# A change to a kernel

A Trainium2 kernel in Tile for eight cores. Each change is traced through the code before it is run; then its result is given, and at the end why.

## The inputs

From the reference program:

~~~python
kernel_name = 'mk_adaln_ffn_d1_seqx_r2_a36507'
~~~

The reference program's inputs, by name, type and shape, before any split over the cores:

~~~text
x: bfloat16 [4, 1024, 1024]
fside_BxSxS_0: bfloat16 [4, 1024, 1024]
cond_512: bfloat16 [4, 256]
L0_cond_w: bfloat16 [1024]
L0_cond_u: bfloat16 [1024]
L0_ffn_weight: bfloat16 [1024, 1024]
L0_ffn_bias: bfloat16 [1024]
~~~

## The kernel

This version passes the check below.

~~~python
from contextlib import ExitStack
from concourse import mybir, bass
from concourse.libnrt import PhysicalAddress, logical_to_physical_core_id, get_dma_mask_from_physical
from concourse.masks import make_identity
AF = mybir.ActivationFunctionType
OP = mybir.AluOpType
AX = mybir.AxisListType
ET = mybir.EngineType
BF = mybir.dt.bfloat16
F32 = mybir.dt.float32
CORES = ("core_a", "core_b", "hbm")
NB = 4
ORDER = """
c1 kca0 kcb0 eka0 cpe ekva0 cw c2 ce cs ekb0 c3 sl0 c7 wred id0a0
euk0 id0b0 c6 cu sd0a0 ekvb0 wsg wd id10 eukve0 sl2 wpe1 sd0b0 wpe0 c4 sd10
wcp1 in00 kc1 wcp0 kc2 in10 ek1 sn00 c5 sn10 ent cde0 ekm1 aek2 ekv1 eukvo0
cdo0 wbc euk1 lne0 eukvo1 id01 xb01 rqe0 eukve1 id11 xb00 lno0 sd01 rqo0 xb11 cne0
nme0 ek2 ekv2 cno0 sd11 euk2 in01 nmo0 tabS in11 a2a0 id02 sn01 cde1 sig0 id12
cdo1 g00 sig2 in02 sn11 xb12 sig1 f0a0 sd02 g10 sig3 f1a0 sd12 f0b0 tabE xb13
o00 lne1 f1b0 xb02 rqe1 sn02 snd00 cne1 lno1 kc3 rqo1 cno1 xb03 nme1 in12 nmo1
aek3 eukve2 cde2 a2a1 sn12 lne2 cdo2 xb10 eukvo2 lno2 o10 cne2 ek3 g01 cno2 g11
snd10 rqe2 ekv3 f0a1 rqo2 id03 nme2 f0b1 nmo2 sl3 id13 a2a2 f1a1 o01 euk3 snd01
f1b1 sd03 sd13 g02 in03 in13 o11 g12 snd11 f0a2 sn03 cde3 eukve3 sn13 f0b2 lne3
rqe3 o02 cdo3 eukvo3 snd02 f1a2 lno3 rqo3 cne3 cno3 nme3 nmo3 f1b2 a2a3 o12 snd12
g03 g13 f0xa3 f0xb3 f0ya3 o0x3 f0yb3 snd0x3 f1xa3 o0y3 f1xb3 snd0y3 f1ya3 o1x3 f1yb3 snd1x3
o1y3 snd1y3
""".split()
ENGINE = """
sl0:S wred:V wsg:G eukve0:V sl2:S c4:G wcp1:S wcp0:S ekv1:V eukvo0:G eukvo1:V xb01:V
eukve1:G xb00:V xb11:G ekv2:G id02:V id12:G g00:V xb12:G g10:G xb13:G xb02:G xb03:G
eukve2:G xb10:G eukvo2:V g01:V g11:V ekv3:V id03:G sl3:S id13:G g02:G g12:V eukve3:G
eukvo3:V g03:V g13:V
"""
EUK = 'dass'
INJ_DVE = '23'
K4 = True
XPE = ''
LATE = '23'
E30 = 10686474581524.463
def input_shard_spec():
    return {
        "x": (None, CORES, None),
        "fside_BxSxS_0": (None, None, CORES),
        "L0_cond_w": (CORES,),
        "L0_cond_u": (CORES,),
        "L0_ffn_weight": (CORES, None),
    }
def kernel(tc, ins, outs):
    nc = tc.nc
    V, S, G, T, SP = nc.vector, nc.scalar, nc.gpsimd, nc.tensor, nc.sync
    x, kv, cond = ins["x"], ins["fside_BxSxS_0"], ins["cond_512"]
    w, u = ins["L0_cond_w"], ins["L0_cond_u"]
    wt, bias = ins["L0_ffn_weight"], ins["L0_ffn_bias"]
    out = outs[0]
    groups = [list(range(8))]
    with (
        tc.sbuf_pool(name="const", bufs=1) as cp,
        tc.sbuf_pool(name="work", bufs=2) as wp,
        tc.psum_pool(name="ptr", bufs=2) as ptr,
        tc.psum_pool(name="pu", bufs=2) as pu,
        tc.psum_pool(name="pf", bufs=2) as pf,
        tc.psum_pool(name="po", bufs=2) as po,
    ):
        wall = cp.tile([128, 8, 1024], BF, name="wall")
        arecv = [cp.tile([128, 8, 128], BF, name=f"arecv{b}") for b in range(NB)]
        pieces = [
            [(i * n, n) for i in range(1024 // n)] for n in (512, 512, 512, 256)
        ]
        orecv = [
            [cp.tile([128, 7, n], BF, name=f"orecv{b}_{lo}") for lo, n in pieces[b]] for b in range(NB)
        ]
        vts = [cp.tile([128, 2, n], BF, name=f"vt{i}") for i, n in enumerate((512, 512, 1024))]
        vt = [vts[0][:, :, :], vts[1][:, :, :], vts[2][:, :, 0:512], vts[2][:, :, 512:1024]]
        xt = [cp.tile([128, 8, 128], BF, name=f"xt{b}") for b in range(NB)]
        xrow = [cp.tile([128, 1024], BF, name=f"xrow{b}") for b in range(NB)]
        wsb = cp.tile([128, 1024], BF, name="wsb")
        condr = cp.tile([NB, 256], BF, name="condr")
        wu = cp.tile([128, 2], BF, name="wu")
        biasb = cp.tile([128, 1024], BF, name="biasb")
        def load_xrow(b):
            SP.dma_start(out=xrow[b][:], in_=x[b])
        with tc.manual_schedule(engines={ET.SP, ET.Activation}):
            for i, (lo, n) in enumerate(((0, 1), (1, 1), (2, 2))):
                SP.dma_start_transpose(out=vts[i][:], in_=kv[lo : lo + n].rearrange("b (m e) c -> (b m) (e c)", e=2))
            for b in range(NB):
                if str(b) not in XPE:
                    SP.dma_start_transpose(out=xt[b][:], in_=x[b])
            S.dma_start(out=condr[:], in_=cond[:, :])
            S.preload_act_table_set("natural_log_exp_and_others")
            S.dma_start(out=wu[:, 0:1], in_=w[:].rearrange("(c o) -> c o", o=1))
            S.dma_start(out=wu[:, 1:2], in_=u[:].rearrange("(c o) -> c o", o=1))
            S.dma_start(out=wsb[:], in_=wt[:, :])
            for b in map(int, XPE):
                load_xrow(b)
            SP.dma_start(out=biasb[:], in_=bias[:].rearrange("(o f) -> o f", o=1).broadcast_to([128, 1024]))
            for b in range(NB):
                if str(b) not in XPE + LATE:
                    load_xrow(b)
        pid = SP.partition_id()
        ident = cp.tile([128, 128], BF, name="ident")
        make_identity(nc, ident[:])
        def small(name, n=NB, p=128):
            return cp.tile([p, n], F32, name=name)
        ones, sums, sdiag = small("ones", 128, NB), small("sums", 1, NB), small("sdiag", NB, NB)
        tf, dec, dec2, fac, lnfac, cap, lnf, lna = (small(n) for n in ("tf", "dec", "dec2", "fac", "lnfac", "cap", "lnf", "lna"))
        half1, slackb, uf, eu, kcap, ew, e1, tiny, thirty, lnhalf, asum, al2 = (
            small(n, 1) for n in ("half1", "slackb", "uf", "eu", "kcap", "ew", "e1", "tiny", "thirty", "lnhalf", "asum", "al2")
        )
        diag = [cp.tile([128, 128], BF, name=f"diag{b}") for b in range(NB)]
        power = [ident, diag[0]] + [cp.tile([128, 128], BF, name=f"power{i}") for i in (2, 3) if K4]
        dec4 = small("dec4")
        sgn = cp.tile([128, 1024], BF, name="sgn")
        wdiag = cp.tile([128, 128], BF, name="wdiag")
        wmine = cp.tile([128, 1024], BF, name="wmine")
        dummy = cp.tile([128, 256], BF, name="dummy")
        xb = [[cp.tile([128, 512], F32, name=f"xb{b}{h}") for h in range(2)] for b in range(NB)]
        aek = {}
        for b in map(int, INJ_DVE):
            aek[b] = [cp.tile([128, 513], BF, name=f"aek{b}{e}") for e in range(2)]
            G.memset(aek[b][0][:, 512:513], 0.0)
            G.memset(aek[b][1][:, 0:1], 0.0)
        engine = {n: {"S": S, "V": V, "G": G}[e] for n, e in (p.split(":") for p in ENGINE.split())}
        st = [dict(v=vt[b]) for b in range(NB)]
        g = {}
        ops = {}
        with (
            tc.manual_schedule(engines={ET.Activation, ET.PE, ET.DVE, ET.Pool, ET.SP}),
            ExitStack() as stack,
        ):
            def ent():
                cc = g["cc"] = stack.enter_context(
                    tc.collective(
                        replica_groups=groups,
                        shared_outs=[wall[:]] + [t[:] for t in arecv] + [t[:] for ts in orecv for t in ts],
                        sems=1 + NB + sum(len(p) for p in pieces) + 3,
                    )
                )
                g["sw"], g["sa"], g["so"], g["loc"] = cc.sems[0], cc.sems[1 : 1 + NB], cc.sems[1 + NB : -3], cc.sems[-3:]
            sent = []
            def warm(n):
                ps = po.tile([128, 512], F32, name="pout")
                for _ in range(n):
                    T.matmul(ps[:, 0:256], dummy[:, 0:128], dummy[:], start=True, stop=True)
            def c1():
                V.tensor_reduce(sums[:], condr[:], AX.X, OP.add)
                V.tensor_scalar(sdiag[:], ident[0:NB, 0:NB], sums[:, 0:1], None, OP.mult)
            def cpe():
                g["pc"] = pu.tile([128, NB], F32, name="pc", tag="u")
                T.matmul(g["pc"][:], ones[:], sdiag[:], start=True, stop=True)
            def cw():
                S.activation(ew[:], wu[:, 0:1], AF.Exp)
                S.activation(e1[:], ew[:], AF.Exp, scale=-1.0, bias=lnhalf[:, 0:1])
            def c2():
                V.tensor_scalar(tf[:], g["pc"][:], -1.0, 80.0, OP.mult, OP.min)
            def ce():
                S.activation(tf[:], tf[:], AF.Exp)
            def c3():
                V.tensor_scalar(tf[:], tf[:], 1.0, None, OP.add)
                V.reciprocal(tf[:], tf[:])
                V.tensor_scalar(dec[:], tf[:], 1.0, e1[:, 0:1], OP.add, OP.mult)
                V.tensor_scalar(diag[0][:], ident[:], dec[:, 0:1], None, OP.mult)
                V.tensor_tensor(dec2[:], dec[:], dec[:], OP.mult)
                if K4:
                    V.tensor_scalar(power[2][:], ident[:], dec2[:, 0:1], None, OP.mult)
                    V.tensor_scalar(power[3][:], ident[:], dec2[:, 0:1], dec[:, 0:1], OP.mult, OP.mult)
                    V.tensor_tensor(dec4[:], dec2[:], dec2[:], OP.mult)
            def cs():
                V.tensor_copy(uf[:], wu[:, 1:2])
                V.tensor_scalar(slackb[:], uf[:], -1.0, 30.0, OP.mult, OP.add)
                V.tensor_scalar(kcap[:], slackb[:], 30.0, 88.0, OP.max, OP.min)
            def cu():
                S.activation(eu[:], uf[:], AF.Exp)
            def c4():
                eng = engine["c4"]
                eng.tensor_scalar(fac[:], tf[:], 0.2, 0.8, OP.mult, OP.add)
                eng.tensor_scalar(cap[:], fac[:], 1e8, None, OP.mult)
                for b in range(1, NB):
                    eng.tensor_scalar(diag[b][:], ident[:], dec[:, b : b + 1], None, OP.mult)
            def c7():
                S.activation(lnf[:], tf[:], AF.Ln, scale=0.5, bias=half1[:, 0:1])
            def c6():
                V.tensor_scalar(lna[:], lnf[:], ew[:, 0:1], None, OP.subtract)
            def c5():
                S.activation(lnfac[:], fac[:], AF.Ln)
            def wred():
                if engine["wred"] is S:
                    S.activation(wmine[:], wsb[:], AF.Abs, accum_out=asum[:, 0:1])
                else:
                    V.tensor_reduce(asum[:], wsb[:], AX.X, OP.add, apply_absolute_value=True)
            def wsg():
                engine["wsg"].tensor_scalar(sgn[:], wsb[:], 0.0, 0.5, OP.is_ge, OP.subtract)
            def wd():
                V.tensor_scalar(al2[:], asum[:], 2.0 / 1024.0, None, OP.mult)
                V.tensor_scalar(wdiag[:], ident[:], al2[:, 0:1], None, OP.mult)
            def wpe(h):
                g[h] = po.tile([128, 512], F32, name="pout")
                for i in range(4):
                    cb = h * 4 + i
                    T.matmul(g[h][:, i * 128 : (i + 1) * 128], sgn[:, cb * 128 : (cb + 1) * 128], wdiag[:], start=True, stop=True)
            def wcp(h):
                cols = slice(h * 512, (h + 1) * 512)
                if engine[f"wcp{h}"] is S:
                    S.activation(wmine[:, cols], g[h][:], AF.Copy)
                else:
                    V.tensor_copy(wmine[:, cols], g[h][:])
            def wbc():
                cc = g["cc"]
                inc = cc.remote_dma_broadcast_einops(wall[:], wmine[:], remote_sem=g["sw"], repeat="R p f -> S p R f")
                cc.wait_inc(g["sw"], inc, acquire=[wall[:]])
                for b in map(int, LATE):
                    G.memset(xrow[b][0:1, 0:1], 0.0)
                    load_xrow(b)
            def sig_t(b):
                pt = st[b]["sigt"] = ptr.tile([128, 8, 128], BF, name="pt")
                for j in range(8):
                    T.transpose(pt[:, j, :], xrow[b][:, j * 128 : (j + 1) * 128], ident[:])
            def sigmoid(b):
                S.activation(xt[b][:], st[b]["sigt"][:] if str(b) in XPE else xt[b][:], AF.Sigmoid)
            def kc0(h):
                kc = st[0][f"kc{h}"] = cp.tile([128, 2, 256], BF, name=f"kc0{h}")
                V.tensor_scalar(kc[:], vt[0][:, :, 256 * h : 256 * h + 256], 30.0, None, OP.min)
            def ek0(h):
                ek = st[0][f"ek{h}"] = cp.tile([128, 2, 256], BF, name=f"ek0{h}")
                S.activation(ek[:], st[0][f"kc{h}"][:], AF.Exp)
            def ekv0(h):
                if h == 0:
                    st[0]["ekv"] = wp.tile([128, 2, 512], BF, name="ekv")
                cols = slice(256 * h, 256 * h + 256)
                V.tensor_tensor(st[0]["ekv"][:, :, cols], st[0][f"ek{h}"][:], st[0]["v"][:, :, cols], OP.mult)
            def id00(h):
                ea, eb = st[0]["ek0"], st[0].get("ek1")
                up = st[0][f"ud0{h}"] = pu.tile([128, 512], F32, name="up", tag="u")
                cur = ea if h == 0 else eb
                T.matmul(up[:, 0:256], ident[:], cur[:, 0, :], start=True, stop=False)
                if h == 1:
                    T.matmul(up[:, 0:1], diag[0][:], ea[:, 1, 255:256], start=False, stop=False)
                T.matmul(up[:, 1:256], diag[0][:], cur[:, 1, 0:255], start=False, stop=True)
            def sd00(h):
                a2 = dec2[:, 0:1].broadcast_to([128, 256])
                if h == 0:
                    st[0]["rd0"] = wp.tile([128, 512], BF, name="rd0")
                res = st[0]["rd0"]
                cols = slice(256 * h, 256 * h + 256)
                V.tensor_tensor_scan(
                    res[:, cols], a2, st[0][f"ud0{h}"][:, 0:256], 0.0 if h == 0 else res[:, 255:256], OP.mult, OP.add
                )
            def id10():
                ea, eb = st[0]["ek0"], st[0]["ek1"]
                up = st[0]["ud1"] = pu.tile([128, 512], F32, name="up", tag="u")
                T.matmul(up[:, 0:256], ident[:], ea[:, 1, :], start=True, stop=False)
                T.matmul(up[:, 256:512], ident[:], eb[:, 1, :], start=False, stop=False)
                T.matmul(up[:, 0:255], diag[0][:], ea[:, 0, 1:256], start=False, stop=False)
                T.matmul(up[:, 255:511], diag[0][:], eb[:, 0, :], start=False, stop=True)
            def by4(t):
                return [t[:, r % 2, r // 2 :: 2] for r in range(4)]
            def mac(out_ap, i, src, start=False, stop=False):
                T.matmul(out_ap, power[i][:], src, start=start, stop=stop)
            def k4_id00(h):
                xs = by4(st[0][f"ek{h}"])
                up = st[0][f"ud0{h}"] = pu.tile([128, 512], F32, name="up", tag="u")
                mac(up[:, 0:128], 0, xs[0], start=True)
                if h == 1:
                    before = by4(st[0]["ek0"])
                    for i in (1, 2, 3):
                        mac(up[:, 0:1], i, before[4 - i][:, 127:128])
                for i in (1, 2, 3):
                    mac(up[:, 1:128], i, xs[4 - i][:, 0:127], stop=i == 3)
            def k4_sd00(h):
                if h == 0:
                    st[0]["rd0"] = wp.tile([128, 512], BF, name="rd0")
                res = st[0]["rd0"]
                V.tensor_tensor_scan(
                    res[:, 128 * h : 128 * h + 128],
                    dec4[:, 0:1].broadcast_to([128, 128]),
                    st[0][f"ud0{h}"][:, 0:128],
                    0.0 if h == 0 else res[:, 127:128],
                    OP.mult,
                    OP.add,
                )
            def k4_id10():
                xa, xc = by4(st[0]["ek0"]), by4(st[0]["ek1"])
                up = st[0]["ud1"] = pu.tile([128, 512], F32, name="up", tag="u")
                mac(up[:, 0:128], 0, xa[3], start=True)
                mac(up[:, 128:256], 0, xc[3])
                for i in (1, 2, 3):
                    mac(up[:, 0:127], i, xa[i - 1][:, 1:128])
                    mac(up[:, 127:255], i, xc[i - 1], stop=i == 3)
            def k4_inject(back):
                xs = by4(st[0]["ekv"])
                up = st[0][f"un{back}"] = pu.tile([128, 512], F32, name="up", tag="u")
                mac(up[:, 0:256], 0, xs[3 if back else 0], start=True)
                for i in (1, 2, 3):
                    if back:
                        mac(up[:, 0:255], i, xs[i - 1][:, 1:256], stop=i == 3)
                    else:
                        mac(up[:, 1:256], i, xs[4 - i][:, 0:255], stop=i == 3)
            def k4_scan(nm, back):
                res = st[0][f"r{nm}{back}"] = wp.tile([128, 512], BF, name=f"r{nm}{back}")
                step = -1 if back else 1
                V.tensor_tensor_scan(
                    res[:, 0:256][:, ::step],
                    dec4[:, 0:1].broadcast_to([128, 256]),
                    st[0][f"u{nm}{back}"][:, 0:256][:, ::step],
                    0.0,
                    OP.mult,
                    OP.add,
                )
            def k4_combine(nm, e):
                ctr = st[0]["euk"][:, e, :] if nm == "d" else st[0][f"eukv{e}"][:]
                ps = st[0][f"c{nm}{e}"] = pf.tile([128, 512], F32, name="ps", tag="f")
                mac(ps[:], 0, ctr, start=True)
                for r in (e, e + 2):
                    o = ps[:, r // 2 :: 2]
                    for i in (1, 2):
                        if nm == "n":
                            mac(o, abs(r - i), by4(st[0]["ekv"])[i])
                        else:
                            mac(o[:, 0:128], abs(r - i), by4(st[0]["ek0"])[i])
                            mac(o[:, 128:256], abs(r - i), by4(st[0]["ek1"])[i])
                    mac(o, r, st[0][f"r{nm}0"][:, 0:256])
                    mac(o, 3 - r, st[0][f"r{nm}1"][:, 0:256], stop=r == e + 2)
            def front_kc(b):
                st[b]["kc"] = wp.tile([128, 2, 512], BF, name="kc")
                V.tensor_scalar(st[b]["kc"][:], st[b]["v"][:], kcap[:, 0:1] if EUK[b] == "a" else 30.0, None, OP.min)
            def front_ek(b):
                st[b]["ek"] = st[b]["E"] = wp.tile([128, 2, 512], BF, name="E")
                S.activation(st[b]["ek"][:], st[b]["kc"][:], AF.Exp)
            def front_ekm(b):
                st[b]["ek"] = wp.tile([128, 2, 512], BF, name="ekm", bufs=1)
                V.tensor_scalar(st[b]["ek"][:], st[b]["E"][:], E30, None, OP.min)
            def front_aek(b):
                S.activation(aek[b][0][:, 0:512], st[b]["kc"][:, 0, :], AF.Exp, bias=lna[:, b : b + 1])
                S.activation(aek[b][1][:, 1:513], st[b]["kc"][:, 1, :], AF.Exp, bias=lna[:, b : b + 1])
            def front_ekv(b):
                st[b]["ekv"] = wp.tile([128, 2, 512], BF, name="ekv")
                engine[f"ekv{b}"].tensor_tensor(st[b]["ekv"][:], st[b]["ek"][:], st[b]["v"][:], OP.mult)
            def front_sl(b):
                st[b]["sl"] = wp.tile([128, 2, 512], F32, name="slack", bufs=1)
                if engine[f"sl{b}"] is V:
                    V.tensor_scalar(st[b]["sl"][:], st[b]["v"][:], uf[:, 0:1], 30.0, OP.add, OP.min)
                else:
                    S.activation(st[b]["sl"][:], st[b]["v"][:], AF.Relu, scale=-1.0, bias=slackb[:, 0:1])
            def front_euk(b):
                st[b]["euk"] = wp.tile([128, 2, 512], BF, name="euk")
                if EUK[b] == "a":
                    V.tensor_scalar(st[b]["euk"][:], st[b]["E"][:], eu[:, 0:1], E30, OP.mult, OP.min)
                elif engine[f"sl{b}"] is V:
                    S.activation(st[b]["euk"][:], st[b]["sl"][:], AF.Exp)
                else:
                    S.activation(st[b]["euk"][:], st[b]["sl"][:], AF.Exp, scale=-1.0, bias=thirty[:, 0:1])
            def front_eukv(b, e):
                st[b][f"eukv{e}"] = wp.tile([128, 512], BF, name=f"eukv{e}")
                engine[f"eukv{'eo'[e]}{b}"].tensor_tensor(st[b][f"eukv{e}"][:], st[b]["euk"][:, e, :], st[b]["v"][:, e, :], OP.mult)
            SRC = {"d": "ek", "n": "ekv"}
            def inject(b, nm, back):
                if b == 0 and (nm == "d" or K4):
                    return (k4_id10() if K4 else id10()) if nm == "d" else k4_inject(back)
                d, src = diag[b][:], st[b][SRC[nm]]
                if nm == "d" and b in aek:
                    up = st[b][f"u{nm}{back}"] = wp.tile([128, 512], BF, name=f"ub{back}")
                    eng = engine[f"id{back}{b}"]
                    if back:
                        eng.tensor_tensor(up[:], src[:, 1, :], aek[b][0][:, 1:513], OP.add)
                    else:
                        eng.tensor_tensor(up[:], src[:, 0, :], aek[b][1][:, 0:512], OP.add)
                    return
                up = pu.tile([128, 512], F32, name="up", tag="u")
                if not back:
                    T.matmul(up[:], ident[:], src[:, 0, :], start=True, stop=False)
                    T.matmul(up[:, 1:512], d, src[:, 1, 0:511], start=False, stop=True)
                else:
                    T.matmul(up[:], ident[:], src[:, 1, :], start=True, stop=False)
                    T.matmul(up[:, 0:511], d, src[:, 0, 1:512], start=False, stop=True)
                st[b][f"u{nm}{back}"] = up
            def scan(b, nm, back):
                if b == 0 and K4:
                    return k4_scan(nm, back)
                a2 = dec2[:, b : b + 1].broadcast_to([128, 512])
                up = st[b][f"u{nm}{back}"]
                res = wp.tile([128, 512], BF, name=f"r{nm}{back}")
                if not back:
                    V.tensor_tensor_scan(res[:], a2, up[:], 0.0, OP.mult, OP.add)
                else:
                    V.tensor_tensor_scan(res[:, ::-1], a2, up[:, ::-1], 0.0, OP.mult, OP.add)
                st[b][f"r{nm}{back}"] = res
            def combine(b, nm, e):
                if b == 0 and K4:
                    return k4_combine(nm, e)
                d = diag[b][:]
                ctr = st[b]["euk"][:, e, :] if nm == "d" else st[b][f"eukv{e}"][:]
                fe, bo = st[b][f"r{nm}0"], st[b][f"r{nm}1"]
                ps = pf.tile([128, 512], F32, name="ps", tag="f")
                T.matmul(ps[:], ident[:], ctr, start=True, stop=False)
                T.matmul(ps[:], d if e else ident[:], fe[:], start=False, stop=False)
                T.matmul(ps[:], ident[:] if e else d, bo[:], start=False, stop=True)
                st[b][f"c{nm}{e}"] = ps
            def ln(b, e):
                st[b][f"ln{e}"] = wp.tile([128, 512], F32, name=f"ln{e}", bufs=1)
                S.activation(st[b][f"ln{e}"][:], st[b][f"cd{e}"][:], AF.Ln, bias=tiny[:, 0:1])
            def rq(b, e):
                st[b][f"rq{e}"] = wp.tile([128, 512], BF, name=f"rq{e}")
                S.activation(st[b][f"rq{e}"][:], st[b][f"ln{e}"][:], AF.Exp, scale=-1.0, bias=lnfac[:, b : b + 1])
            def num(b, e):
                if "at" not in st[b]:
                    st[b]["at"] = wp.tile([128, 8, 128], BF, name="at")
                atv = st[b]["at"][:].rearrange("c s q -> c (s q)").rearrange("c (m e) -> c e m", e=2)
                V.scalar_tensor_tensor(atv[:, e, :], st[b][f"rq{e}"][:], cap[:, b : b + 1], st[b][f"cn{e}"][:], OP.min, OP.mult)
            def a2a(b):
                cc, sa = g["cc"], g["sa"]
                inc = cc.remote_dma_broadcast_einops(arecv[b][:], st[b]["at"][:], remote_sem=sa[b], rearrange="R p S q -> S p R q")
                cc.wait_inc(sa[b], inc, acquire=[arecv[b][:]])
            def xbias(b, h):
                cols = slice(h * 512, (h + 1) * 512)
                engine[f"xb{h}{b}"].tensor_tensor(xb[b][h][:], xrow[b][:, cols], biasb[:, cols], OP.add)
            def gate(b, h):
                st[b][f"am{h}"] = wp.tile([128, 4, 128], BF, name=f"am{h}")
                blk = slice(4 * h, 4 * h + 4)
                engine[f"g{h}{b}"].tensor_tensor(st[b][f"am{h}"][:], arecv[b][:, blk, :], xt[b][:, blk, :], OP.mult)
            def ffn(b, i, part):
                lo, n = pieces[b][i]
                if part == 0:
                    st[b][f"po{i}"] = po.tile([128, 512], F32, name="pout")
                for r in range(4 * part, 4 * part + 4):
                    T.matmul(
                        st[b][f"po{i}"][:, 0:n],
                        st[b][f"am{part}"][:, r % 4, :],
                        wall[:, lo // 128 : (lo + n) // 128, r * 128 : (r + 1) * 128],
                        start=r == 0,
                        stop=r == 7,
                    )
            def ffn_out(b, i):
                lo, n = pieces[b][i]
                h, c = lo // 512, lo % 512
                ob = st[b][f"ob{i}"] = cp.tile([128, n], BF, name=f"ob{b}_{i}")
                V.tensor_tensor(ob[:], st[b][f"po{i}"][:, 0:n], xb[b][h][:, c : c + n], OP.add)
            def send(b, i):
                lo, n = pieces[b][i]
                cc, so, loc = g["cc"], g["so"], g["loc"]
                k = len(sent)
                sem, ob, dst_t = so[sum(len(p) for p in pieces[:b]) + i], st[b][f"ob{i}"], orecv[b][i]
                for arm in tc.SwitchCoreId([ET.Pool], n=128):
                    rank = arm.logical % 8
                    base = arm.logical - rank
                    node = arm.node_id_4
                    if rank == 0:
                        inc = 0
                        for r in range(1, 8):
                            src = logical_to_physical_core_id(base + r, node)
                            inc += bin(get_dma_mask_from_physical(src, arm.pa.phys)).count("1")
                        cc.wait_entry_barrier(synchronizes=[])
                        cc.wait_inc(sem, inc, acquire=[dst_t[:]])
                    else:
                        dst = PhysicalAddress.from_phys(logical_to_physical_core_id(base, node), node_id=node)
                        mask = get_dma_mask_from_physical(arm.pa.phys, dst.phys)
                        if k >= 3:
                            settle(k - 3, mask)
                        cc.remote_dma(
                            dst_t[:, rank - 1, :],
                            ob[:],
                            remote_sem=sem,
                            pid=dst.pnc,
                            routing_id=dst.rid,
                            dma_engine_mask=mask,
                            local_sem=loc[k % 3],
                        )
                sent.append(ob)
                ov = out[b].rearrange("(r q) o -> q r o", q=128)[:, :, lo : lo + n]
                with tc.If(pid == 0):
                    SP.dma_start(out=ov[:, 0, :], in_=ob[:])
                    SP.dma_start(out=ov[:, 1:8, :], in_=dst_t[:])
            def settle(k, mask):
                g["cc"].wait_inc(g["loc"][k % 3], bin(mask).count("1"), block_collective=True)
            def settle_all():
                for arm in tc.SwitchCoreId([ET.Pool], n=128):
                    rank = arm.logical % 8
                    if rank:
                        dst = PhysicalAddress.from_phys(
                            logical_to_physical_core_id(arm.logical - rank, arm.node_id_4), node_id=arm.node_id_4
                        )
                        mask = get_dma_mask_from_physical(arm.pa.phys, dst.phys)
                        for k in range(len(sent) - 3, len(sent)):
                            settle(k, mask)
            for f in (c1, cpe, cw, c2, ce, c3, cs, cu, c4, c5, c6, c7, wred, wsg, wd, wbc, ent):
                ops[f.__name__] = f
            ops["tabS"] = lambda: S.preload_act_table_set("sigmoid_and_others")
            ops["tabE"] = lambda: S.preload_act_table_set("natural_log_exp_and_others")
            def add(name, f, *args):
                ops[name] = lambda: f(*args)
            for h in range(2):
                add(f"wpe{h}", wpe, h)
                add(f"wcp{h}", wcp, h)
                for nm, f in (("kc", kc0), ("ek", ek0), ("ekv", ekv0), ("id0", k4_id00 if K4 else id00), ("sd0", k4_sd00 if K4 else sd00)):
                    add(f"{nm}{'ab'[h]}0", f, h)
            for b in range(NB):
                for nm, f in (
                    ("kc", front_kc), ("ek", front_ek), ("ekv", front_ekv),
                    ("ekm", front_ekm), ("aek", front_aek), ("sl", front_sl), ("euk", front_euk), ("X", sig_t), ("sig", sigmoid), ("a2a", a2a),
                ):
                    add(f"{nm}{b}", f, b)
                for h in range(2):
                    e = "eo"[h]
                    for nm in "dn":
                        add(f"i{nm}{h}{b}", inject, b, nm, h)
                        add(f"s{nm}{h}{b}", scan, b, nm, h)
                        add(f"c{nm}{e}{b}", combine, b, nm, h)
                    for nm, f in (("eukv", front_eukv), ("ln", ln), ("rq", rq), ("nm", num)):
                        add(f"{nm}{e}{b}", f, b, h)
                    for nm, f in (("g", gate), ("xb", xbias)):
                        add(f"{nm}{h}{b}", f, b, h)
                    names = (f"{h}",) if b < 3 else (f"{h}x", f"{h}y")
                    for q, nm in enumerate(names):
                        add(f"o{nm}{b}", ffn_out, b, len(names) * h + q)
                        add(f"snd{nm}{b}", send, b, len(names) * h + q)
                        add(f"f{nm}a{b}", ffn, b, len(names) * h + q, 0)
                        add(f"f{nm}b{b}", ffn, b, len(names) * h + q, 1)
            V.memset(dummy[:], 0.0)
            V.memset(lnhalf[:], -0.6931471805599453)
            V.memset(tiny[:], 1e-19)
            V.memset(half1[:], 0.5)
            V.memset(thirty[:], 30.0)
            V.memset(ones[:], 1.0)
            warm(14)
            for name in ORDER:
                ops[name]()
            settle_all()
~~~

## The check

Each version is built for the chip and then run in the instruction-level simulator with its race detector on. The run must end, and the outputs must be finite and agree with the reference within bounds. A version can fail by a data race, a semaphore race, a deadlock, NaN or inf, wrong values, a read of memory that it has not written, or a refusal by the build. The simulator fills memory that was never written with NaN and refuses most reads of bytes that still belong to an earlier tile. Tile gives a tile its slot at its first write; tiles of one tag take their slots in the order in which the code first writes them, while other ready work may be reordered; a deadlock over slots is found when the kernel is built. The race detector takes semaphore waits and drains, with what follows from them, as order. Queue order serves between TensorE's matmuls and transposes, except in the row-tile case below; on another engine it does not order a compute instruction's write after an earlier compute instruction's read, whatever the distance. It also counts as data races, when nothing orders them, two engines on one PSUM bank and 32-partition quadrant, reads included; two matmuls from different row tiles of one tiling mode into one bank and quadrant; and two Pool instructions in which different Q7 cores both read or both write the same 16 partitions, the cores being counted from each operand's start partition. A wait on an engine's compute instruction covers its earlier compute instructions. Most reads of SBUF or PSUM bytes last written under another tensor's name are refused, padding included.

## Change 1, to the kernel above

~~~diff
--- before.py
+++ after.py
@@ -11,31 +11,32 @@
 CORES = ("core_a", "core_b", "hbm")
 NB = 4
 ORDER = """
-c1 kca0 kcb0 eka0 cpe ekva0 cw c2 ce cs ekb0 c3 sl0 c7 wred id0a0
-euk0 id0b0 c6 cu sd0a0 ekvb0 wsg wd id10 eukve0 sl2 wpe1 sd0b0 wpe0 c4 sd10
-wcp1 in00 kc1 wcp0 kc2 in10 ek1 sn00 c5 sn10 ent cde0 ekm1 aek2 ekv1 eukvo0
-cdo0 wbc euk1 lne0 eukvo1 id01 xb01 rqe0 eukve1 id11 xb00 lno0 sd01 rqo0 xb11 cne0
-nme0 ek2 ekv2 cno0 sd11 euk2 in01 nmo0 tabS in11 a2a0 id02 sn01 cde1 sig0 id12
-cdo1 g00 sig2 in02 sn11 xb12 sig1 f0a0 sd02 g10 sig3 f1a0 sd12 f0b0 tabE xb13
-o00 lne1 f1b0 xb02 rqe1 sn02 snd00 cne1 lno1 kc3 rqo1 cno1 xb03 nme1 in12 nmo1
-aek3 eukve2 cde2 a2a1 sn12 lne2 cdo2 xb10 eukvo2 lno2 o10 cne2 ek3 g01 cno2 g11
-snd10 rqe2 ekv3 f0a1 rqo2 id03 nme2 f0b1 nmo2 sl3 id13 a2a2 f1a1 o01 euk3 snd01
-f1b1 sd03 sd13 g02 in03 in13 o11 g12 snd11 f0a2 sn03 cde3 eukve3 sn13 f0b2 lne3
-rqe3 o02 cdo3 eukvo3 snd02 f1a2 lno3 rqo3 cne3 cno3 nme3 nmo3 f1b2 a2a3 o12 snd12
-g03 g13 f0xa3 f0xb3 f0ya3 o0x3 f0yb3 snd0x3 f1xa3 o0y3 f1xb3 snd0y3 f1ya3 o1x3 f1yb3 snd1x3
-o1y3 snd1y3
+c1 kca0 kcb0 eka0 cpe cw ekva0 c2 ce cs ekb0 c3 wred wsg c7 id0a0
+ekvb0 sl2 wd sl0 wpe0 sd0a0 wcp0 wpe1 euk0 id0b0 kc1 c4 kc2 id10 sd0b0 c5
+wcp1 ent sd10 cu in00 eukvo0 sn00 wbc X2 ek1 cde0 eukve0 ekm1 ek2 in10 euk1
+lne0 sn10 cdo0 rqe0 xb02 id01 sd01 lno0 cne0 rqo0 xb03 nme0 cno0 tabS ekv1 nmo0
+id11 sd11 X3 sig0 a2a0 in01 xb13 sig2 eukvo1 sn01 cde1 sig1 xb12 cdo1 g00 sig3
+g10 in11 xb10 eukve1 sn11 tabE f0a0 lne1 xb00 f0b0 lno1 c6 ekv2 o00 rqe1 cne1
+nme1 rqo1 snd00 cno1 nmo1 aek2 f1a0 xb01 kc3 a2a1 id02 aek3 f1b0 id12 sd02 g01
+in02 o10 ek3 in12 xb11 g11 sd12 snd10 euk2 f0a1 sn02 sl3 f0b1 eukvo2 o01 cde2
+euk3 eukve2 sn12 cdo2 lne2 snd01 rqe2 id03 f1a1 ekv3 sd03 lno2 cne2 rqo2 nme2 cno2
+nmo2 id13 f1b1 a2a2 sd13 in03 in13 eukvo3 o11 g12 cde3 snd11 g02 eukve3 cdo3 lne3
+rqe3 f0a2 sn03 lno3 rqo3 f0b2 sn13 o02 f1a2 snd02 cne3 cno3 nme3 nmo3 f1b2 a2a3
+o12 snd12 g03 g13 wm f0xa3 f0xb3 f0ya3 o0x3 f0yb3 snd0x3 f1xa3 o0y3 f1xb3 snd0y3 f1ya3
+o1x3 f1yb3 snd1x3 o1y3 snd1y3
 """.split()
 ENGINE = """
-sl0:S wred:V wsg:G eukve0:V sl2:S c4:G wcp1:S wcp0:S ekv1:V eukvo0:G eukvo1:V xb01:V
-eukve1:G xb00:V xb11:G ekv2:G id02:V id12:G g00:V xb12:G g10:G xb13:G xb02:G xb03:G
-eukve2:G xb10:G eukvo2:V g01:V g11:V ekv3:V id03:G sl3:S id13:G g02:G g12:V eukve3:G
-eukvo3:V g03:V g13:V
+wred:S wsg:V sl2:S sl0:V wcp0:S c4:G wcp1:S eukvo0:G eukve0:G xb02:G xb03:G ekv1:G
+xb13:V eukvo1:G xb12:G g00:V g10:V xb10:G eukve1:V xb00:V ekv2:G xb01:G id02:V id12:G
+g01:V xb11:G g11:V sl3:S eukvo2:G eukve2:G id03:V ekv3:G id13:G eukvo3:G g12:V g02:V
+eukve3:V g03:V g13:V
 """
 EUK = 'dass'
 INJ_DVE = '23'
-K4 = True
-XPE = ''
-LATE = '23'
+K4 = False
+XPE = '23'
+LATE = '1'
+WARM = 12
 E30 = 10686474581524.463
 def input_shard_spec():
     return {
@@ -137,8 +138,8 @@
                 )
                 g["sw"], g["sa"], g["so"], g["loc"] = cc.sems[0], cc.sems[1 : 1 + NB], cc.sems[1 + NB : -3], cc.sems[-3:]
             sent = []
-            def warm(n):
-                ps = po.tile([128, 512], F32, name="pout")
+            def warm(n, pool=po, **kw):
+                ps = pool.tile([128, 512], F32, **kw) if kw else pool.tile([128, 512], F32, name="pout")
                 for _ in range(n):
                     T.matmul(ps[:, 0:256], dummy[:, 0:128], dummy[:], start=True, stop=True)
             def c1():
@@ -207,9 +208,6 @@
                 cc = g["cc"]
                 inc = cc.remote_dma_broadcast_einops(wall[:], wmine[:], remote_sem=g["sw"], repeat="R p f -> S p R f")
                 cc.wait_inc(g["sw"], inc, acquire=[wall[:]])
-                for b in map(int, LATE):
-                    G.memset(xrow[b][0:1, 0:1], 0.0)
-                    load_xrow(b)
             def sig_t(b):
                 pt = st[b]["sigt"] = ptr.tile([128, 8, 128], BF, name="pt")
                 for j in range(8):
@@ -409,6 +407,10 @@
                 cc, sa = g["cc"], g["sa"]
                 inc = cc.remote_dma_broadcast_einops(arecv[b][:], st[b]["at"][:], remote_sem=sa[b], rearrange="R p S q -> S p R q")
                 cc.wait_inc(sa[b], inc, acquire=[arecv[b][:]])
+                if b == 0:
+                    for c in map(int, LATE):
+                        G.memset(xrow[c][0:1, 0:1], 0.0)
+                        load_xrow(c)
             def xbias(b, h):
                 cols = slice(h * 512, (h + 1) * 512)
                 engine[f"xb{h}{b}"].tensor_tensor(xb[b][h][:], xrow[b][:, cols], biasb[:, cols], OP.add)
@@ -482,6 +484,7 @@
                             settle(k, mask)
             for f in (c1, cpe, cw, c2, ce, c3, cs, cu, c4, c5, c6, c7, wred, wsg, wd, wbc, ent):
                 ops[f.__name__] = f
+            ops["wm"] = lambda: warm(WARM, pu, name="up", tag="u")
             ops["tabS"] = lambda: S.preload_act_table_set("sigmoid_and_others")
             ops["tabE"] = lambda: S.preload_act_table_set("natural_log_exp_and_others")
             def add(name, f, *args):
~~~

### Trace

1. Hunks in the diff's order.
   - `ORDER` is rewritten: every queue's issue order moves, and `X2`, `X3` and `wm` are added.
   - `ENGINE` is rewritten: `wred` moves to S, `wsg` to V, and several `eukv`, `xb`, `g`, `id`, `ekv` ops move between V and G. `sl0` stays V; `sl2` and `sl3` stay S.
   - `K4 = False`: batch 0 uses `id00`, `sd00`, `id10` and the general inject, scan and combine. `power` loses two tiles and `dec4` is not written.
   - `XPE = '23'`: `xt[2]`, `xt[3]` come from PE transposes in `ptr`. `LATE = '1'`: only `xrow[1]` loads late. `WARM = 12`.
   - `warm` takes a pool and keywords.
   - `wbc` loses the late loads; `a2a` gains them at `b == 0`.
   - `ops["wm"]` adds a warm-up in pool `pu`, tag `u`.

2. ORDER, pool `pu`, tag `u`, 2 slots. First writes run: `pc`, `id0a0`, `id0b0`, `id10`, `in00`, `in10`, `id01`, `id11`, `in01`, `in11`, `in02`, `in12`, `in03`, `in13`, `wm`. Each needs the tile two earlier released.
   - First trips: `id0b0` needs `pc` read (`c2`, earlier); `id10` needs `sd0a0`, earlier; `in00` needs `sd0b0`, earlier.
   - Middle trip: `in01` needs `sd01`, earlier.
   - Last: `in13` needs `sn12`, earlier; `wm` needs `sn03`, earlier. The tag is in order.

3. Pool `po`, 2 slots: start-up warm, `wpe0`, `wpe1`, then the ffn tiles. `f0a0` needs `wcp0` and `f1a0` needs `wcp1`, both earlier. `f0a1` needs `o00`, `f1a1` needs `o10`, `f0a2` needs `o01`. `f1ya3` needs `o0y3`, which stands before `f1xb3`. Pool `pf`: `cne0` needs `lne0`, `cno0` needs `lno0`, `cde1` needs `nme0`, and `cne3`, `cno3` need `lne3`, `lno3`. All come earlier in the list.

4. SBUF pool `wp`, two-slot tags. `kc`: `kc1`, `kc2`, `kc3`; the third needs `ek1`, earlier. `E`: `ek3` needs `ekm1` and `euk1`, both earlier. `ekv`: `ekv2` needs `in00` and `in10`; `ekv3` needs `in01` and `in11`; both hold.

5. Tags with an explicit `bufs=1`: `ekm` (only b = 1), `ln0`, `ln1`, and `slack`. The line is `st[b]["sl"] = wp.tile([128, 2, 512], F32, name="slack", bufs=1)`. The default tag is the name, so batches 0, 2 and 3 share one slot.
   - In the old list: `sl0`, `euk0`, `sl2`, `euk2`, `sl3`, `euk3`. Each reader stands before the next writer.
   - In the new list: `... id0a0 ekvb0 sl2 wd sl0 wpe0 sd0a0 wcp0 wpe1 euk0 ...`, then much later `snd10 euk2 f0a1 sn02 sl3`, then `euk3`.
   - So the first writes run `sl2`, `sl0`, `sl3`. Can `sl0` obtain the slot?

6. Following the slot. `sl2` is S: `S.activation(st[b]["sl"][:], st[b]["v"][:], AF.Relu, ...)` takes it for batch 2. Its only reader is `euk2`: `EUK[2]` is `'s'` and its engine is not V, so `S.activation(st[b]["euk"][:], st[b]["sl"][:], AF.Exp, scale=-1.0, ...)`. The slot is released after that.
   - `sl0` is V: `V.tensor_scalar(st[b]["sl"][:], ...)`. It must wait for `euk2` on S.
   - `euk0` is S and reads batch 0's tile, so it waits for `sl0`.
   - On S, `euk0` stands before `euk2`, and `manual_schedule(engines={ET.Activation, ET.PE, ET.DVE, ...})` holds ACT in the written order; the Trainium skill also has ScalarE as strict FIFO.
   - The ring is `sl0` → `euk2` → `euk0` → `sl0`. No timing opens it.

7. Could it escape through reordering? `sl2` and `sl0` are on different engines, but tiles of one tag are first written in code order, so `sl2` goes first. Even were S free to lift `euk2` over `euk0`, V is also in written order. `sd0a0` and `sd0b0` follow `sl0` on V, and `kc2`'s successors and `euk2`'s own tile still stand behind them: `euk` has two slots, taken by `euk0`, `euk1`, so `euk2` needs `euk0`'s tile, which needs `sl0`. A second ring confirms the first.

8. Remaining places, briefly. K4 off: `id10` clears the bank once with `start=True` on columns 0:256. Columns 256:512 with `start=False` then overwrite, since the Trainium skill's PSUM page says a start clears the bits of the whole bank. `ud1` is 512 wide, as the general `scan` reads. `dec4` and `power[2]`, `power[3]` have no reader left.

9. XPE: `load_xrow(2)` and `load_xrow(3)` run in the first block, and `X2`, `X3` fill two `ptr` slots of 8·128·2 = 2048 bytes, one bank each. `sig2` and `sig3` read `sigt` afterwards and write `xt[2]`, `xt[3]` before `g02` and `g03`. The operands are legal: PE writes PSUM, ScalarE reads it.

10. LATE: `xrow[1]` is loaded in `a2a0`; its readers `xb01` and `xb11` come later. `xb02`, `xb03`, `xb12` and `xb13` read rows loaded early, and `xb00`, `xb10` read `xrow[0]`, also early.

11. `wred` on S writes junk to `wmine` and the sum to `asum`; `wcp0` and `wcp1` overwrite both halves of `wmine` before `wbc` sends it. `wd` on V reads `asum` later. `wm` reads `dummy`, which `V.memset(dummy[:], 0.0)` fills. Nothing here fails before the slot ring.

12. Weighing: the sole fault is the one-slot `slack` tag, whose writer order flipped to `sl2` before `sl0` while `euk2` still follows `euk0`. It holds on every schedule and should be met while the kernel is built, before any simulated access. The forecast is a deadlock over slots.

Verdict before the run: it deadlocks (chance of passing: 3 in 100).

### Result

The version deadlocked.

~~~text
concourse.bass_interp.DeadlockException: Deadlock detected!
Tile slack_274 (needed by I-275, InstTensorScalarPtr from kernel.py::338) is waiting for a slot of tag 'slack' (without tag= or offset=, a tile's tag is its name) of pool 'work' (bufs=1); all of that tag's slots are held by slack_270.
Tile up_304 (needed by I-305, InstMatmult from kernel.py::248) is waiting for a slot of tag 'u' of pool 'pu' (bufs=2); all of that tag's slots are held by up_266, up_291.
If the tiles on a line above must be live at the same time, raise bufs= for their tag or give some of them another tag.
Core 0, ins I-282, InstTensorScalarPtr from kernel.py::242 deadlocked waiting for instruction I-275, InstTensorScalarPtr from kernel.py::338 to start in instruction I-282
Core 0, ins I-290, InstActivation from kernel.py::346 deadlocked waiting for instruction I-275, InstTensorScalarPtr from kernel.py::338 to complete in instruction I-290
Core 0, ins I-296, InstTensorScalarPtr from kernel.py::322 deadlocked waiting for instruction I-282, InstTensorScalarPtr from kernel.py::242 to start in instruction I-296
Core 0, ins I-303, InstTensorScalarPtr from kernel.py::322 deadlocked waiting for instruction I-296, InstTensorScalarPtr from kernel.py::322 to start in instruction I-303
Core 0, ins I-306, InstMatmult from kernel.py::249 deadlocked waiting for instruction I-305, InstMatmult from kernel.py::248 to start in instruction I-306
Core 0, ins I-307, InstMatmult from kernel.py::250 deadlocked waiting for instruction I-305, InstMatmult from kernel.py::248 to start in instruction I-307
Core 0, ins I-307, InstMatmult from kernel.py::250 deadlocked waiting for instruction I-306, InstMatmult from kernel.py::249 to start in instruction I-307
Core 0, ins I-308, InstMatmult from kernel.py::251 deadlocked waiting for instruction I-307, InstMatmult from kernel.py::250 to start in instruction I-308
[cut]
~~~

## Trying a fix

Steps 5 and 6 found this ring: slack_270 is batch 2's tile, slack_274 batch 0's at I-275 (`sl0`), and I-290 is `euk0`. The `pu` line follows, as `sd0a0` stands behind `sl0`. `sl2` must come after `euk0`; a second slot would cost 4 KiB per partition.

~~~diff
--- before.py
+++ after.py
@@ -13,5 +13,5 @@
 ORDER = """
 c1 kca0 kcb0 eka0 cpe cw ekva0 c2 ce cs ekb0 c3 wred wsg c7 id0a0
-ekvb0 sl2 wd sl0 wpe0 sd0a0 wcp0 wpe1 euk0 id0b0 kc1 c4 kc2 id10 sd0b0 c5
+ekvb0 wd sl0 wpe0 sd0a0 wcp0 wpe1 euk0 sl2 id0b0 kc1 c4 kc2 id10 sd0b0 c5
 wcp1 ent sd10 cu in00 eukvo0 sn00 wbc X2 ek1 cde0 eukve0 ekm1 ek2 in10 euk1
 lne0 sn10 cdo0 rqe0 xb02 id01 sd01 lno0 cne0 rqo0 xb03 nme0 cno0 tabS ekv1 nmo0
~~~

The `slack` writers become `sl0`, `sl2`, `sl3`, each after the previous tile's only reader, so the ring is gone and no space is added. The other tags, recounted in `pu`, `po`, `pf` and `work`, find their slots released earlier in the list. The remaining risk is a fault that the deadlock hid, in the batch 0 path without `K4`, the PE transposes or the late load; none shows in the code, so a pass is likely. Chance of passing: 90 in 100.

The patched version passed the check.

The run confirms that the ring was the only fault this check catches; nothing ran on a chip. The patch cures it by order alone and takes no more space. It gives up only the early place of `sl2`, ahead of `sl0` and `euk0`. "`sl2` must come after `euk0`" holds only while the tag has one slot: the slot count in `front_sl` is another place to mend, which this run does not test. No run tested a hunk of the change alone.

## Why change 1 failed

Tiles of one tag take their slots in the order in which the code first writes them, and `name="slack", bufs=1` in `front_sl` gives batches 0, 2 and 3 one slot. The same line stands in the passing kernel. There the order `sl0`, `euk0`, `sl2`, `euk2`, `sl3`, `euk3` protected it, because each tile's reader stood before the next writer.

On a chip. The build stops while the instructions are being ordered, so no program exists and nothing reaches a chip.

The trace in hindsight. Steps 5 and 6 decided it: the flipped order of `sl2` and `sl0`, then the ring through `euk2` and `euk0` on S.

Step 1 is false in "`sl0` stays V": the old `ENGINE` has `sl0:S` and the new one `sl0:V`. Step 6 used the new engine correctly.

The patched version moves only `sl2`, to just after `euk0`. Its pass settles that steps 8 to 11 passed over no second fault that this check catches.

To carry over. When a reorder changes the order of the first writes within a tag, find for each tile the earlier tile whose slot it takes. Check that no use of that earlier tile waits, through data, through another slot or through its place on an engine held in written order, for an instruction that needs the later tile.
